# A change to a kernel

A Trainium2 kernel in Tile for eight cores. Each change is traced through the code before it is run; then its result is given, and at the end why.

## The inputs

From the reference program:

~~~python
kernel_name = 'mk_conv_preact_d1_conv_nchw512_2eafdf'
def setup_float32(seed: int = 0):
    np.random.seed(seed)
    _w = jnp.asarray
    def _rec_inputs():
        import jax
        import jax.numpy as jnp
        _gk = jax.random.key(0)
        x = -0.0002928 + 1 * jax.random.normal(jax.random.fold_in(_gk, 1), (8, 512, 32, 32), jnp.float32)
        return x
    x = _rec_inputs()
    def _L0_conv_setup():
        import jax, jax.numpy as jnp
        import numpy as np
        B, C1, C2, N, F, HEADS, E = (8, 512, 512, 2, 32, 4, 0.5)
        C = int(C2 * E)
        HD = C // HEADS
        BN_EPS = 0.001
        def conv2d(x, w, pad):
            return jax.lax.conv_general_dilated(x, w, (1, 1), [(pad, pad), (pad, pad)], dimension_numbers=('NCHW', 'OIHW', 'NCHW'))
        def bn_eval(x, p):
            g, b, m, v = p
            s = (g / jnp.sqrt(v + BN_EPS))[:, None, None]
            return (x - m[:, None, None]) * s + b[:, None, None]
        def cbs(x, w, p, pad):
            return jax.nn.silu(bn_eval(conv2d(x, w, pad), p))
        def bot_attention(x, qkv_w, rw, rh):
            b, c, h, w = x.shape
            hw = h * w
            qkv = conv2d(x, qkv_w, 0).reshape(b, 3, HEADS, HD, hw)
            q, k, v = (qkv[:, 0], qkv[:, 1], qkv[:, 2])
            r = (rw + rh).reshape(1, HEADS, HD, hw)
            logits = jnp.einsum('bhdi,bhdj->bhij', q, k + r) * HD ** (-0.5)
            a = jax.nn.softmax(logits, axis=-1)
            out = jnp.einsum('bhij,bhdj->bhdi', a, v)
            return out.reshape(b, c, h, w)
        key = jax.random.key(0)
        ks = iter(jax.random.split(key, 32))
        def nrm(shape, s=0.05):
            return jax.random.normal(next(ks), shape, jnp.float32) * s
        def bnp(cc):
            return jnp.stack([1.0 + 0.1 * jax.random.normal(next(ks), (cc,), jnp.float32), 0.1 * jax.random.normal(next(ks), (cc,), jnp.float32), 0.1 * jax.random.normal(next(ks), (cc,), jnp.float32), 0.5 + jax.random.uniform(next(ks), (cc,), jnp.float32)])
        return {'x': jax.random.normal(next(ks), (B, C1, F, F), jnp.float32), 'cv1_w': nrm((2 * C, C1, 1, 1)), 'cv1_bn': bnp(2 * C), 'cv2_w': nrm((C2, (2 + N) * C, 1, 1)), 'cv2_bn': bnp(C2), 'm_cv1_w': nrm((N, C, C, 3, 3)), 'm_cv1_bn': jnp.stack([bnp(C) for _ in range(N)]), 'm_qkv_w': nrm((N, 3 * C, C, 1, 1)), 'm_rw': jax.random.normal(next(ks), (N, 1, HEADS, HD, 1, F), jnp.float32), 'm_rh': jax.random.normal(next(ks), (N, 1, HEADS, HD, F, 1), jnp.float32), 'm_cv2_w': nrm((N, C, C, 1, 1)), 'm_cv2_bn': jnp.stack([bnp(C) for _ in range(N)])}
    _L0_conv_all = _L0_conv_setup()
    _L0_conv_in = {k: v for k, v in _L0_conv_all.items() if k in ('cv1_w', 'cv1_bn', 'cv2_w', 'cv2_bn', 'm_cv1_w', 'm_cv1_bn', 'm_qkv_w', 'm_rw', 'm_rh', 'm_cv2_w', 'm_cv2_bn', )}
    del _L0_conv_all
    return {
        "x": x,
        "L0_conv_cv1_w": _L0_conv_in["cv1_w"],
        "L0_conv_cv1_bn": _L0_conv_in["cv1_bn"],
        "L0_conv_cv2_w": _L0_conv_in["cv2_w"],
        "L0_conv_cv2_bn": _L0_conv_in["cv2_bn"],
        "L0_conv_m_cv1_w": _L0_conv_in["m_cv1_w"],
        "L0_conv_m_cv1_bn": _L0_conv_in["m_cv1_bn"],
        "L0_conv_m_qkv_w": _L0_conv_in["m_qkv_w"],
        "L0_conv_m_rw": _L0_conv_in["m_rw"],
        "L0_conv_m_rh": _L0_conv_in["m_rh"],
        "L0_conv_m_cv2_w": _L0_conv_in["m_cv2_w"],
        "L0_conv_m_cv2_bn": _L0_conv_in["m_cv2_bn"],
    }
def setup_inputs():
    return {k: jnp.asarray(v).astype(jnp.bfloat16) for k, v in setup_float32(0).items()}
~~~

## The kernel

This version passes the check below.

~~~python
from contextlib import ExitStack
import concourse.bass as bass
from concourse import mybir
from concourse.libnrt import PhysicalAddress
from concourse.masks import make_identity
from concourse.replica_groups import get_dma_mask_from_physical, logical_to_physical_core_id
BF = mybir.dt.bfloat16
F32 = mybir.dt.float32
ACT = mybir.ActivationFunctionType
ALU = mybir.AluOpType
ENG = mybir.EngineType
GROUPS = [list(range(8))]
def input_shard_spec():
    mesh = ("core_a", "core_b", "hbm")
    return {
        "x": (mesh, None, None, None),
        "L0_conv_m_cv1_w": ("core_a", "core_b", "hbm", None, None),
        "L0_conv_m_qkv_w": ("core_a", "core_b", "hbm", None, None),
        "L0_conv_m_cv2_w": ("core_a", "core_b", "hbm", None, None),
        "L0_conv_cv2_w": (("core_a", "core_b"), "hbm", None, None),
    }
def kernel(tc, ins, outs):
    with ExitStack() as es:
        K(tc, ins, outs[0], es).run()
class K:
    def __init__(self, tc, ins, out, es):
        self.tc, self.nc, self.ins, self.out, self.es = tc, tc.nc, ins, out, es
        pool = lambda name, bufs, **k: es.enter_context(tc.tile_pool(name=name, bufs=bufs, **k))
        self.cp = pool("cp", 1)
        self.pp = pool("pp", 2)
        PS = bass.MemoryType.PSUM
        self.psS = pool("psS", 2, space=PS)
        self.psA = pool("psA", 1, space=PS)
        self.psM = pool("psM", 3, space=PS)
        self.dr = pool("dr", 1, space=bass.MemoryType.DRAM)
    def pS(self, dt=F32, shape=(128, 2, 512)):
        return self.psS.tile(list(shape), dt, name="pS", tag="pS")
    def pA(self):
        return self.psA.tile([128, 4, 65], F32, name="pA", tag="pA")
    def pA_warm(self):
        return self.psA.tile([128, 512], F32, name="pA", tag="pA")
    def pM(self, dt=F32, shape=(128, 512)):
        return self.psM.tile(list(shape), dt, name="pM", tag="pM")
    def load(self):
        nc, cp, ins = self.nc, self.cp, self.ins
        self.x_sb = cp.tile([128, 4, 1024], BF, name="x_sb")
        xv = ins["x"][0].rearrange("(t p) h w -> p t (h w)", p=128)
        self.m1n = m1n = cp.tile([128, 1152], BF, name="m1n", tag="v", bufs=2)
        self.w1n = w1n = cp.tile([128, 4, 512], BF, name="w1n", tag="q", bufs=2)
        self.qkn = qkn = cp.tile([128, 3, 128], BF, name="qkn")
        self.m2n = m2n = cp.tile([128, 128], BF, name="m2n")
        self.c2n = c2n = cp.tile([128, 512], BF, name="c2n", tag="ship", bufs=2)
        self.bnn = bnn = cp.tile([64, 128], BF, name="bnn")
        self.rw = cp.tile([128, 2, 2, 32], BF, name="rw")
        self.rh = cp.tile([128, 2, 2, 32], BF, name="rh")
        nc.sync.dma_start(m1n[:], ins["L0_conv_m_cv1_w"][0].rearrange("o i a b -> o (i a b)"))
        for t in range(4):
            (nc.sync if t % 2 else nc.scalar).dma_start(self.x_sb[:, t], xv[:, t])
        nc.scalar.dma_start(w1n[:], ins["L0_conv_cv1_w"].rearrange("(t p) i a b -> p t (i a b)", p=128))
        nc.sync.dma_start(bnn[0:16], ins["L0_conv_cv1_bn"].rearrange("k (t p) -> (k t) p", p=128))
        nc.sync.dma_start(bnn[16:32], ins["L0_conv_cv2_bn"].rearrange("k (t p) -> (k t) p", p=128))
        nc.sync.dma_start(bnn[32:48], ins["L0_conv_m_cv1_bn"].rearrange("n k (t p) -> (n k t) p", p=128))
        nc.sync.dma_start(bnn[48:64], ins["L0_conv_m_cv2_bn"].rearrange("n k (t p) -> (n k t) p", p=128))
        nc.sync.dma_start(qkn[:], ins["L0_conv_m_qkv_w"][0].rearrange("(j o) i a b -> o j (i a b)", j=3))
        nc.sync.dma_start(m2n[:], ins["L0_conv_m_cv2_w"][0].rearrange("o i a b -> o (i a b)"))
        nc.sync.dma_start(c2n[:], ins["L0_conv_cv2_w"].rearrange("o i a b -> o (i a b)"))
        for n in range(2):
            nc.sync.dma_start(self.rw[:, n], ins["L0_conv_m_rw"][n].rearrange("z (t e) d a b -> (z e d) t (a b)", e=2))
            nc.sync.dma_start(self.rh[:, n], ins["L0_conv_m_rh"][n].rearrange("z (t e) d a b -> (z e d) t (a b)", e=2))
    def warm(self, n):
        for _ in range(n):
            self.nc.tensor.matmul(self.wps[:], self.wz[:, 0:128], self.wz[:], start=True, stop=True)
    def constants(self):
        nc, cp = self.nc, self.cp
        self.RC = cp.tile([128, 64], F32, name="RC")
        self.nrc = 0
        self.late = []
        self.step = 0
        self.ones = cp.tile([128, 16], BF, name="ones")
        nc.vector.memset(self.ones[:], 1.0)
        self.wz = cp.tile([128, 512], BF, name="wz", tag="z")
        nc.vector.memset(self.wz[:], 0.0)
        self.wps = self.pA_warm()
        self.ident = ident = cp.tile([128, 128], BF, name="ident")
        make_identity(nc, ident[:])
        self.gm = gm = cp.tile([128, 128], F32, name="gm", tag="ship", bufs=2)
        nc.gpsimd.memset(gm[:], 1.0 / 16.0)
        gm3 = gm[:].rearrange("p (a b) -> p a b", b=16)
        nc.gpsimd.affine_select(out=gm3, in_=gm3, compare_op=ALU.is_ge, fill=0.0, base=0,
                                pattern=[[-16, 8], [0, 16]], channel_multiplier=1)
        nc.gpsimd.affine_select(out=gm3, in_=gm3, compare_op=ALU.is_ge, fill=0.0, base=15,
                                pattern=[[16, 8], [0, 16]], channel_multiplier=-1)
        self.eps = cp.tile([128, 2], F32, name="eps")
        nc.vector.memset(self.eps[:, 0:1], 1e-5)
        nc.vector.memset(self.eps[:, 1:2], 1e-3)
        self.tiny = cp.tile([128, 1], F32, name="tiny")
        nc.scalar.activation(self.tiny[:], self.eps[:, 0:1], ACT.Sqrt)
        for y in self.yp:
            for r in (0, 33):
                nc.gpsimd.memset(y[:, :, r, :], 0.0)
                nc.gpsimd.memset(y[:, :, 1:33, r], 0.0)
        self.y0 = cp.tile([128, 2, 1024], BF, name="y0")
    def bn_transpose(self):
        self.pbn = self.pS(BF, (128, 64))
        self.nc.tensor.transpose(self.pbn[:], self.bnn[:], self.ident[0:64, 0:64])
    def bn_gather(self):
        nc, cp, pbn = self.nc, self.cp, self.pbn
        self.prm = prm = cp.tile([128, 4, 16], F32, name="prm")
        nc.vector.tensor_copy(prm[:, :, 0:8].rearrange("p k (a t) -> p a k t", a=2),
                              pbn[:, 0:32].rearrange("p (a k t) -> p a k t", a=2, k=4))
        for i in range(2):
            nc.vector.tensor_copy(prm[:, :, 8 + 4 * i:12 + 4 * i].rearrange("p k (n t) -> p n k t", n=2),
                                  pbn[:, 32 + 16 * i:48 + 16 * i].rearrange("p (n k t) -> p n k t", n=2, k=4))
        self.bnt = cp.tile([128, 16], F32, name="bntmp")
        nc.scalar.activation(self.bnt[:], prm[:, 3], ACT.Sqrt, bias=self.eps[:, 1:2])
    def bn_params(self):
        nc, cp = self.nc, self.cp
        g, b, m, v = (self.prm[:, k] for k in range(4))
        self.hs = hs = cp.tile([128, 16], F32, name="hs")
        self.hb = hb = cp.tile([128, 16], F32, name="hb")
        self.fs = fs = cp.tile([128, 16], F32, name="fs")
        self.fb = fb = cp.tile([128, 16], F32, name="fb")
        tmp = self.bnt
        nc.vector.reciprocal(tmp[:], tmp[:])
        nc.vector.tensor_tensor(fs[:], tmp[:], g, op=ALU.mult)
        nc.vector.tensor_tensor(tmp[:], fs[:], m, op=ALU.mult)
        nc.vector.tensor_tensor(fb[:], b, tmp[:], op=ALU.subtract)
        self.ns = ns = cp.tile([128, 16], F32, name="ns")
        nc.gpsimd.tensor_scalar(hs[:], fs[:], 0.5, 0.0, op0=ALU.mult, op1=ALU.add)
        nc.gpsimd.tensor_scalar(ns[:], fs[:], -0.5, 0.0, op0=ALU.mult, op1=ALU.add)
        nc.gpsimd.tensor_scalar(hb[:], fb[:], 0.5, 0.0, op0=ALU.mult, op1=ALU.add)
    def wino_weights(self):
        nc, pp = self.nc, self.pp
        w = self.m1n[:].rearrange("o (i a b) -> o b a i", a=3, b=3)
        t = pp.tile([128, 3, 128], F32, name="P", tag="P", bufs=5)
        self.u12 = u = pp.tile([128, 2, 3, 128], BF, name="P", tag="P", bufs=5)
        nc.gpsimd.tensor_tensor(t[:], w[:, 0], w[:, 2], op=ALU.add)
        nc.gpsimd.tensor_tensor(u[:, 0], t[:], w[:, 1], op=ALU.add)
        nc.gpsimd.tensor_tensor(u[:, 1], t[:], w[:, 1], op=ALU.subtract)
    def prep_weights(self, i):
        nc = self.nc
        if i == 0:
            w = self.m1n[:].rearrange("o (i a b) -> o b a i", a=3, b=3)
            blocks = [w[:, b, a] for b in (0, 2) for a in range(3)]
        elif i == 1:
            blocks = [self.u12[:, b, a] for b in range(2) for a in range(3)]
        else:
            blocks = [self.qkn[:, j] for j in range(3)] + [self.m2n[:]] + [self.c2n[:, 128 * k:128 * k + 128] for k in range(4)]
        nb = len(blocks)
        pw = self.pS(BF, (128, 16, 128))
        for b in range(nb):
            nc.tensor.transpose(pw[:, b], blocks[b], self.ident[:])
        if i == 1:
            nc.scalar.mul(self.mine[i], pw[:, 0:nb], 0.5)
        else:
            nc.scalar.copy(self.mine[i], pw[:, 0:nb])
    def send_weights(self, i):
        cc, every = self.cc, self.every
        inc = cc.remote_dma_broadcast_einops(every[i][:], self.mine[i].rearrange("p a b -> p (a b)"),
                                             remote_sem=cc.sems[i], repeat="R p f -> S p R f")
        return inc
    def w_conv(self, n, kt, j, dy, m):
        i, half = (0, j // 3) if j in (0, 3) else (1, j - 1)
        c = 128 * (3 * half + dy)
        return self.every[i][:, 4 * n + 2 * m + kt, c:c + 128]
    def w_qk(self, n, kt, j, m):
        ot = 2 * j + m
        return self.every[2][:, 4 * n + 2 * (ot // 3) + kt, 128 * (ot % 3):128 * (ot % 3) + 128]
    def w_v(self, n, kt):
        return self.every[2][:, 4 * n + 2 + kt, 128:384]
    def w_m2(self, n, kt, m):
        return self.every[2][:, 4 * n + 2 * m + kt, 384:512]
    def w_c2(self, kt, m):
        c = 512 + 128 * (kt % 4)
        return self.every[2][:, 2 * m + kt // 4, c:c + 128]
    def cv1_weights(self, kt):
        nc = self.nc
        pw = self.pM(BF, (128, 512))
        for ot in range(4):
            nc.tensor.transpose(pw[:, 128 * ot:128 * ot + 128], self.w1n[:, ot, 128 * kt:128 * kt + 128], self.ident[:])
        nc.scalar.copy(self.w1T[:, kt], pw[:])
    def gn_stats(self):
        nc, cp, x_sb = self.nc, self.cp, self.x_sb
        st = cp.tile([128, 3, 2, 6], F32, name="st")
        self.mv = mv = cp.tile([128, 4, 2], F32, name="mv")
        junk = cp.tile([128, 1024], BF, name="junk", tag="rr")
        self.sq = sq = cp.tile([128, 4], F32, name="sq")
        for t in (0, 1, 2):
            for h in range(2):
                nc.vector.bn_stats(st[:, t, h], x_sb[:, t, 512 * h:512 * h + 512])
            nc.vector.bn_aggr(mv[:, t], st[:, t].rearrange("p a b -> p (a b)"))
        nc.scalar.activation(junk[:], x_sb[:, 3], ACT.Identity, scale=1.0 / 1024, accum_out=mv[:, 3, 0:1])
        nc.scalar.activation(junk[:], x_sb[:, 3], ACT.Square, scale=1.0 / 32, accum_out=mv[:, 3, 1:2])
        nc.vector.tensor_mul(sq[:, 0:3], mv[:, 0:3, 0], mv[:, 0:3, 0])
        nc.vector.tensor_add(mv[:, 0:3, 1], mv[:, 0:3, 1], sq[:, 0:3])
    def gn_groups_mm(self):
        mv = self.mv
        self.pg = pg = self.pS(F32, (128, 4, 2))
        self.nc.tensor.matmul(pg[:].rearrange("p a b -> p (a b)"), self.gm[:], mv[:].rearrange("p a b -> p (a b)"), start=True, stop=True)
    def gn_groups(self):
        nc, cp = self.nc, self.cp
        sq, pg = self.sq, self.pg
        gst = cp.tile([128, 4, 2], F32, name="gst")
        self.gsc = gsc = cp.tile([128, 4], F32, name="gsc")
        self.gbi = gbi = cp.tile([128, 4], F32, name="gbi")
        nc.vector.tensor_copy(gst[:], pg[:])
        nc.vector.tensor_mul(sq[:], gst[:, :, 0], gst[:, :, 0])
        nc.vector.tensor_sub(gsc[:], gst[:, :, 1], sq[:])
        nc.scalar.activation(gsc[:], gsc[:], ACT.Sqrt, bias=self.eps[:, 0:1])
        self.bn_gather()
        nc.vector.reciprocal(gsc[:], gsc[:])
        nc.vector.scalar_tensor_tensor(gbi[:], gst[:, :, 0], -1.0, gsc[:], op0=ALU.mult, op1=ALU.mult)
    def gn_apply(self):
        nc = self.nc
        gsc, gbi = self.gsc, self.gbi
        self.xn = self.cp.tile([128, 4, 1024], BF, name="xn", tag="xn")
        for t in range(4):
            nc.vector.tensor_scalar(self.xn[:, t], self.x_sb[:, t], gsc[:, t:t + 1], gbi[:, t:t + 1], op0=ALU.mult, op1=ALU.add)
    def silu_act(self, dst, p, slot, key=None, folded=False):
        sc, bi = (2.0, 0.0) if folded else (self.fs[:, slot:slot + 1], self.fb[:, slot:slot + 1])
        self.nc.scalar.activation(dst, p, ACT.Silu, bias=bi, scale=sc)
    def silu(self, dst, p, slot, key=None, folded=False, slow=False):
        nc = self.nc
        n = 1
        for s in p.shape[1:]:
            n *= s
        self.flush(3)
        T = self.pp.tile([128, 512], F32, name="T", tag="T", bufs=6)
        v = lambda t: t[:, 0:n] if len(dst.shape) == 2 else t[:, 0:n].rearrange("p (r w) -> p r w", w=32)
        h = p
        if not folded:
            H = self.pp.tile([128, 512], F32, name="H", tag="H", bufs=3)
            nc.vector.tensor_scalar(H[:, 0:n], p, self.hs[:, slot:slot + 1], self.hb[:, slot:slot + 1], op0=ALU.mult, op1=ALU.add)
            h = v(H)
        stages = [lambda: nc.scalar.activation(T[:, 0:n], p if folded else H[:, 0:n], ACT.Tanh),
                  lambda: nc.vector.scalar_tensor_tensor(dst, v(T), 1.0, h, op0=ALU.add, op1=ALU.mult)]
        self.push(key, stages, slow)
    def silu2(self, dst, p, slot, extra, key=None, act=False, pool=False, part=None, slow=False):
        nc = self.nc
        Z = self.pp.tile([128, 2, 256], BF, name="Z", tag="Z", bufs=2)
        z = Z[:] if len(dst.shape) == 3 else Z[:].rearrange("p k (r w) -> p k r w", w=32)
        if act:
            for m in range(2):
                nc.scalar.activation(Z[:, m], p[:, m], ACT.Silu, bias=self.fb[:, slot + m:slot + m + 1], scale=self.fs[:, slot + m:slot + m + 1])
            nc.vector.tensor_tensor(dst, extra, z, op=ALU.add)
            return
        self.flush(3)
        T = self.pp.tile([128, 512], F32, name="T", tag="T", bufs=6)
        H = self.pp.tile([128, 512], F32, name="H", tag="H", bufs=3)
        for m in range(2):
            sc, bi = self.hs[:, slot + m:slot + m + 1], self.hb[:, slot + m:slot + m + 1]
            if part is None:
                nc.vector.tensor_scalar(H[:, 256 * m:256 * m + 256], p[:, m], sc, bi, op0=ALU.mult, op1=ALU.add)
            else:
                nc.vector.scalar_tensor_tensor(H[:, 256 * m:256 * m + 256], p[:, m], sc, part[:, m], op0=ALU.mult, op1=ALU.add)
        def finish():
            nc.vector.scalar_tensor_tensor(Z[:].rearrange("p k f -> p (k f)"), T[:], 1.0, H[:], op0=ALU.add, op1=ALU.mult)
            (nc.gpsimd if pool else nc.vector).tensor_tensor(dst, extra, z, op=ALU.add)
        self.push(key, [lambda: nc.scalar.activation(T[:], H[:], ACT.Tanh), finish], slow)
    def push(self, key, stages, slow):
        if not slow:
            stages.pop(0)()
        self.late.append((key, self.step, stages))
    def flush(self, keep=0):
        while len(self.late) > keep:
            for f in self.late.pop(0)[2]:
                f()
    def need(self, *keys):
        for x in self.late:
            if x[0] in keys:
                for f in x[2]:
                    f()
        self.late = [x for x in self.late if x[0] not in keys]
    def age(self):
        for x in self.late:
            if x[1] < self.step:
                x[2].pop(0)()
        self.late = [x for x in self.late if x[2]]
    def inner(self, i, k, r0, nr):
        return self.yp[i][:, k, 1 + r0:1 + r0 + nr, 1:33]
    def cv1(self, m, h):
        nc = self.nc
        p = self.pM()[:] if m < 2 or h else self.pS()[:, 0]
        for kt in range(4):
            nc.tensor.matmul(p, self.w1T[:, kt, 128 * m:128 * m + 128], self.xn[:, kt, 512 * h:512 * h + 512],
                             start=kt == 0, stop=kt == 3)
        if m < 2:
            self.silu(self.y0[:, m, 512 * h:512 * h + 512], p, m, key=f"c{h}", slow=True)
        else:
            self.silu_act(self.inner(0, m - 2, 16 * h, 16), p.rearrange("p (r w) -> p r w", w=32), m)
    def vtrans(self, n, r0, nr, kt=slice(0, 2), eng=("v", "v", "g", "g")):
        self.need(*(f"y{b}" for b in range(max(r0 - 1, 0) // 8, (r0 + nr - 2) // 8 + 1)))
        e = {"v": self.nc.vector, "g": self.nc.gpsimd}
        y = self.yp[n]
        d = [y[:, kt, r0:r0 + nr, k:k + 31:2] for k in range(4)]
        for g, j, x0, x1, op in zip(eng, (1, 2, 0, 3), (1, 2, 0, 1), (2, 1, 2, 3), (ALU.add,) + (ALU.subtract,) * 3):
            e[g].tensor_tensor(self.V[:, kt, j, r0:r0 + nr], d[x0], d[x1], op=op)
    def conv_half(self, c, pair):
        nc, pp = self.nc, self.pp
        n, m, r0, nr, silu = c["arg"]
        k = 16 * nr
        slot = 8 + 2 * n + m
        sc, nsc, bi = (t[:, slot:slot + 1] for t in (self.hs, self.ns, self.hb))
        p = c[pair] = self.pM()[:]
        for half, j in enumerate(pair):
            i = 0
            for kt in range(2):
                for dy in range(3):
                    nc.tensor.matmul(p[:, half * k:half * k + k], self.w_conv(n, kt, j, dy, m), self.V[:, kt, j, dy + r0:dy + r0 + nr],
                                     start=i == 0, stop=i == 5)
                    i += 1
        if pair == (1, 2):
            C = pp.tile([128, 256], F32, name="C", tag="C")
            T = c["T"] = pp.tile([128, 512], F32, name="T", tag="T", bufs=6)
            ev, od = (T[:, 0:2 * k].rearrange("p (a b) -> p b a", b=2)[:, i] for i in range(2))
            nc.vector.tensor_scalar(C[:, 0:k], p[:, 0:k], sc, bi, op0=ALU.mult, op1=ALU.add)
            nc.vector.scalar_tensor_tensor(ev, p[:, k:2 * k], sc, C[:, 0:k], op0=ALU.mult, op1=ALU.add)
            nc.vector.scalar_tensor_tensor(od, p[:, k:2 * k], nsc, C[:, 0:k], op0=ALU.mult, op1=ALU.add)
        if len(c) == 4:
            T, p = c["T"], c[0, 3]
            ev, od = (T[:, 0:2 * k].rearrange("p (a b) -> p b a", b=2)[:, i] for i in range(2))
            nc.vector.scalar_tensor_tensor(ev, p[:, 0:k], sc, ev, op0=ALU.mult, op1=ALU.add)
            nc.vector.scalar_tensor_tensor(od, p[:, k:2 * k], nsc, od, op0=ALU.mult, op1=ALU.add)
            silu(self.z[:, m, 32 * r0:32 * (r0 + nr)], T[:, 0:2 * k], slot, key="z", folded=True)
    def conv(self, n, m, r0, nr, silu):
        c = {"arg": (n, m, r0, nr, silu)}
        self.conv_half(c, (1, 2))
        self.conv_half(c, (0, 3))
    def new_z(self):
        self.z = self.cp.tile([128, 2, 1024], BF, name="z", tag="z")
    def new_part(self):
        self.part = self.cp.tile([128, 4, 4, 256], BF, name="part", tag="xn")
    def layer_tiles(self, n):
        cp, nc = self.cp, self.nc
        self.q = cp.tile([128, 2, 1024], BF, name="q", tag="q", bufs=2)
        self.kr = cp.tile([128, 2, 1024], BF, name="kr", tag="kr", bufs=2)
        self.v = cp.tile([128, 8, 4, 65], BF, name="v", tag="v", bufs=2)
        self.rr = cp.tile([128, 2, 32, 32], BF, name="rr", tag="rr")
        nc.gpsimd.memset(self.v[:, :, :, 64:65], 1.0)
        for k in range(2):
            nc.gpsimd.tensor_tensor(self.rr[:, k], self.rw[:, n, k].unsqueeze(1).to_broadcast([128, 32, 32]),
                                    self.rh[:, n, k].unsqueeze(2).to_broadcast([128, 32, 32]), op=ALU.add)
    def qk(self, n, h, j, m, act=False):
        self.need("z")
        nc = self.nc
        if n == 1 and self.new:
            (self.q, self.kr, self.v), self.new = self.new, None
        hs = slice(512 * h, 512 * h + 512)
        p = self.pM()
        for kt in range(2):
            nc.tensor.matmul(p[:], self.w_qk(n, kt, j, m), self.z[:, kt, hs], start=kt == 0, stop=kt == 1)
        if j == 1:
            nc.vector.tensor_tensor(self.kr[:, m, hs], p[:], self.rr[:, m].rearrange("p a b -> p (a b)")[:, hs], op=ALU.add)
        elif act:
            nc.scalar.copy(self.q[:, m, hs], p[:])
        else:
            nc.vector.tensor_copy(self.q[:, m, hs], p[:])
    def vproj(self, n, h, jg, act=False):
        self.need("z")
        nc = self.nc
        p = self.pM(F32, (128, 2, 256))
        j0 = 4 * h + 2 * jg
        for jj in range(2):
            for kt in range(2):
                nc.tensor.matmul(p[:, jj], self.z[:, kt, 128 * (j0 + jj):128 * (j0 + jj) + 128], self.w_v(n, kt),
                                 start=kt == 0, stop=kt == 1)
        (nc.scalar.copy if act else nc.vector.tensor_copy)(self.v[:, j0:j0 + 2, :, 0:64], p[:].rearrange("p a (h d) -> p a h d", d=64))
    def S(self, b, hp, u):
        nc = self.nc
        s = self.pS()
        for w in range(2):
            jt = 2 * u + w
            for e in range(2):
                nc.tensor.matmul(s[:, e, 256 * w:256 * w + 256], self.kr[64 * e:64 * e + 64, hp, 128 * jt:128 * jt + 128],
                                 self.q[64 * e:64 * e + 64, hp, 256 * b:256 * b + 256], start=True, stop=True)
        key = (b, hp, u // 2)
        if u % 2 == 0:
            self.P[key] = self.pp.tile([128, 2, 2, 512], BF, name="P", tag="P", bufs=5)
        nc.scalar.activation(self.P[key][:, u % 2], s[:], ACT.Exp, scale=0.125)
    def AV(self, b, hp, u):
        nc = self.nc
        if u == 0:
            self.a = self.pA()
        a, P = self.a, self.P[(b, hp, u // 2)]
        for w in range(2):
            jt = 2 * u + w
            for e in range(2):
                for it in range(2):
                    g, c = 2 * e + it, 256 * w + 128 * it
                    nc.tensor.matmul(a[:, g], P[:, u % 2, e, c:c + 128], self.v[:, jt, 2 * hp + e],
                                     start=jt == 0 and g == 0, stop=jt == 7 and g == 3)
        if u == 3:
            if hp == 0:
                self.P[(b,)] = self.pp.tile([128, 2, 256], BF, name="o", tag="o")
            rc = self.RC[:, self.nrc:self.nrc + 4]
            self.nrc += 4
            nc.vector.reciprocal(rc, a[:, :, 64])
            ov = self.P[(b,)][:, :, 128 * hp:128 * hp + 128].rearrange("p t (e d) -> p e t d", d=64)
            av = a[:, :, 0:64].rearrange("p (e t) d -> p e t d", e=2)
            rv = rc.rearrange("p (e t) -> p e t", e=2).unsqueeze(3).to_broadcast([128, 2, 2, 64])
            nc.vector.tensor_tensor(ov, av, rv, op=ALU.mult)
    def proj_t(self, b, act=False):
        nc = self.nc
        c0, nn = self.blocks[b]
        o = self.P[(b,)]
        ao = self.P[(b,)] = self.pp.tile([128, 2, 256], BF, name="a", tag="a")
        pt = self.pM(BF, (128, 2, 256))
        for ct in range(2):
            for it in range(nn // 128):
                nc.tensor.transpose(pt[:, ct, 128 * it:128 * it + 128], o[:, it, 128 * ct:128 * ct + 128], self.ident[:])
        (nc.scalar.copy if act else nc.vector.tensor_copy)(ao[:], pt[:])
    def proj_m(self, n, b, last=False, pool=False):
        nc = self.nc
        c0, nn = self.blocks[b]
        r0, nr = c0 // 32, nn // 32
        if n == 1 and b == 0:
            self.y3 = self.cp.tile([128, 2, 1024], BF, name="y3", tag="z")
        p = self.pM(F32, (128, 2, 256))
        for m in range(2):
            for kt in range(2):
                nc.tensor.matmul(p[:, m], self.w_m2(n, kt, m), self.P[(b,)][:, kt, 0:nn], start=kt == 0, stop=kt == 1)
        dst = self.yp[1][:, :, 1 + r0:1 + r0 + nr, 1:33] if n == 0 else self.y3[:, :, c0:c0 + nn].rearrange("p k (r w) -> p k r w", w=32)
        self.silu2(dst, p, 12 + 2 * n, self.yp[n][:, :, 1 + r0:1 + r0 + nr, 1:33], key=f"w{b}" if n else f"y{b}", act=last, pool=pool)
    def cv2_rhs(self, kt, c0, nn):
        if kt < 2:
            return self.y0[:, kt, c0:c0 + nn]
        if kt < 6:
            return self.inner((kt - 2) // 2, kt % 2, c0 // 32, nn // 32)
        return self.y3[:, kt - 6, c0:c0 + nn]
    def cv2_part(self, b, k):
        self.need(f"c{b // 2}", f"y{b}")
        nc = self.nc
        c0, nn = self.blocks[b]
        p = self.pM(F32, (128, 2, 256))
        for m in range(2):
            for kt in range(6):
                nc.tensor.matmul(p[:, m], self.w_c2(kt, 2 * k + m), self.cv2_rhs(kt, c0, nn), start=kt == 0, stop=kt == 5)
        if b == 3:
            nc.vector.tensor_copy(self.part[:, b, 2 * k:2 * k + 2], p[:])
            return
        for m in range(2):
            slot = 4 + 2 * k + m
            nc.vector.tensor_scalar(self.part[:, b, 2 * k + m], p[:, m], self.hs[:, slot:slot + 1], self.hb[:, slot:slot + 1],
                                    op0=ALU.mult, op1=ALU.add)
    def cv2(self, b, k, act=False, part=False, pool=True):
        self.need(f"c{b // 2}", f"y{b}", f"w{b}")
        nc = self.nc
        if k == 0:
            self.ship_sb[b] = self.cp.tile([128, 4, 256], BF, name="ship", tag="ship", bufs=2)
        c0, nn = self.blocks[b]
        p = self.pM(F32, (128, 2, 256))
        raw = part and b == 3
        if raw:
            nc.tensor.matmul(p[:].rearrange("p k f -> p (k f)"), self.ident[:], self.part[:, b, 2 * k:2 * k + 2].rearrange("p k f -> p (k f)"),
                             start=True, stop=False)
        for m in range(2):
            for kt in range(6 if part else 0, 8):
                nc.tensor.matmul(p[:, m], self.w_c2(kt, 2 * k + m), self.cv2_rhs(kt, c0, nn), start=kt == (6 if part and not raw else 0), stop=kt == 7 and (m == 1 or not raw))
        self.silu2(self.ship_sb[b][:, 2 * k:2 * k + 2], p, 4 + 2 * k, self.x_sb[:, 2 * k:2 * k + 2, c0:c0 + nn], key=f"out{b}", act=act, pool=pool, slow=pool and b > 0,
                   part=self.part[:, b, 2 * k:2 * k + 2] if part and not raw else None)
    def ship(self, b, m0, m1, sem):
        self.need(f"out{b}")
        tc, nc, cc = self.tc, self.nc, self.cc
        c0, nn = self.blocks[b]
        phys = logical_to_physical_core_id
        total = sum(get_dma_mask_from_physical(phys(r), phys(0)).bit_count() for r in range(1, 8))
        ov = self.out.rearrange("r (t p) h w -> p r t (h w)", p=128)
        gat = self.gat[b]
        f0, f1 = m0 * nn, m1 * nn
        sb = self.ship_sb[b]
        for arm in tc.SwitchCoreId([ENG.Pool, ENG.SP], n=128):
            r = arm.logical % 8
            if r:
                tgt = phys(arm.logical - r)
                pa = PhysicalAddress.from_phys(tgt, node_id=arm.pa.node_id)
                cc.remote_dma(gat[r - 1][:, f0:f1] if b < 1 else gat[:, r - 1, f0:f1], sb[:, m0:m1].rearrange("p t f -> p (t f)"), remote_sem=sem, pid=pa.pnc, routing_id=pa.rid,
                              dma_engine_mask=get_dma_mask_from_physical(arm.pa.phys, tgt))
            else:
                cols = slice(c0, c0 + nn)
                nc.sync.dma_start(ov[:, 0, m0:m1, cols], sb[:, m0:m1])
                gv = gat[:].rearrange("r p f -> p r f") if b < 1 else gat[:]
                cc.wait_inc(sem, total, acquire=[gat[:, :, f0:f1]])
                for m in range(m0, m1):
                    nc.sync.dma_start(ov[:, 1:8, m, cols], gv[:, :, m * nn:m * nn + nn])
    def run(self):
        tc, nc, cp = self.tc, self.nc, self.cp
        self.every = [cp.tile([128, 8, n * 128], BF, name=f"every{i}") for i, n in enumerate((6, 6, 8))]
        self.V = cp.tile([128, 2, 4, 34, 16], BF, name="V")
        mine = cp.tile([128, 20, 128], BF, name="mine", tag="kr", bufs=2)
        self.mine = [mine[:, 0:6], mine[:, 6:12], mine[:, 12:20]]
        self.flags = cp.tile([16, 8, 1], F32, name="flags")
        self.gat = [self.dr.tile([7, 128, 1024], BF, name=f"gat{b}") for b in range(1)] + [cp.tile([128, 7, 1024], BF, name=f"gat{b}") for b in range(1, 4)]
        self.blocks = [(256 * b, 256) for b in range(4)]
        self.yp = [cp.tile([128, 2, 34, 34], BF, name=f"yp{i}") for i in range(2)]
        order = {ENG.Pool, ENG.SP, ENG.PE}
        with ExitStack() as es:
            with tc.manual_schedule(engines=order | {ENG.Activation, ENG.DVE}):
                self.load()
                self.cc = es.enter_context(tc.collective(
                    replica_groups=GROUPS, sems=9,
                    shared_outs=[e[:] for e in self.every] + [g[:] for g in self.gat] + [self.flags[:]]))
                self.start()
            with tc.manual_schedule(engines=order | {ENG.Activation, ENG.DVE}):
                self.run_layers()
        unsafe = self.nc.values_load(self.any_flag[0:1, 0:1])
        with tc.If(unsafe != 0):
            with tc.collective(replica_groups=GROUPS, sems=5, shared_outs=[g[:] for g in self.gat]) as self.cc:
                self.redo()
    def start(self):
        nc, cc = self.nc, self.cc
        self.constants()
        self.w1T = self.cp.tile([128, 4, 512], BF, name="w1T", tag="v", bufs=2)
        self.warm(7)
        self.wino_weights()
        self.prep_weights(0)
        incs = [self.send_weights(0)]
        self.gn_stats()
        self.warm(5)
        self.prep_weights(1)
        self.gn_groups_mm()
        incs.append(self.send_weights(1))
        self.bn_transpose()
        self.gn_groups()
        for kt in range(4):
            self.cv1_weights(kt)
        nc.scalar.activation(self.tiny[:], self.bnt[:, 0:1], ACT.Silu)
        self.gn_apply()
        self.warm(3)
        self.bn_params()
        for m in (2, 3):
            for h in range(2):
                self.cv1(m, h)
                kt = slice(m - 2, m - 1)
                if h == 0:
                    self.vtrans(0, 0, 17, kt, "vvvg")
                else:
                    self.vtrans(0, 17, 17, kt, "vvgg" if m == 2 else "vvvg")
        self.prep_weights(2)
        incs.append(self.send_weights(2))
        self.layer_tiles(0)
        for i in range(3):
            cc.wait_inc(cc.sems[i], incs[i], acquire=[self.every[i][:]])
    def check_sums(self):
        nc, cp, cc = self.nc, self.cp, self.cc
        assert self.nrc == 64
        ok = cp.tile([128, 64], F32, name="ok")
        okm = cp.tile([128, 1], BF, name="okm")
        nc.vector.tensor_scalar(ok[:], self.RC[:], 1e-30, 1.0, op0=ALU.is_ge, op1=ALU.mult)
        nc.vector.scalar_tensor_tensor(ok[:], self.RC[:], 1e30, ok[:], op0=ALU.is_le, op1=ALU.mult)
        nc.vector.tensor_reduce(okm[:], ok[:], op=ALU.min, axis=mybir.AxisListType.X)
        p = self.pS(F32, (16, 1))
        nc.tensor.matmul(p[:], self.ones[:], okm[:], start=True, stop=True)
        flag = cp.tile([16, 1], F32, name="flag")
        nc.vector.tensor_scalar(flag[:], p[:], 127.5, 1.0, op0=ALU.is_lt, op1=ALU.mult)
        inc = cc.remote_dma_broadcast_einops(self.flags[:], flag[:], remote_sem=cc.sems[8], repeat="R p f -> S p R f")
        cc.wait_inc(cc.sems[8], inc, acquire=[self.flags[:]])
        self.any_flag = cp.tile([16, 1], mybir.dt.int32, name="any_flag")
        nc.vector.tensor_reduce(self.any_flag[:], self.flags[:, :, 0], op=ALU.max, axis=mybir.AxisListType.X)
    def attend_max(self, b):
        nc, pp = self.nc, self.pp
        c0, nn = self.blocks[b]
        o = self.P[(b,)] = pp.tile([128, nn // 128, 256], BF, name="o", tag="o")
        for h in range(4):
            hp, e = h // 2, h % 2
            rows = slice(64 * e, 64 * e + 64)
            for it in range(nn // 128):
                s = self.pS()
                for j in range(2):
                    nc.tensor.matmul(s[:, j], self.q[rows, hp, c0 + 128 * it:c0 + 128 * it + 128],
                                     self.kr[rows, hp, 512 * j:512 * j + 512], start=True, stop=True)
                mx = pp.tile([128, 1], F32, name="mx", tag="mx")
                sm = pp.tile([128, 1], F32, name="sm", tag="sm")
                nc.vector.tensor_reduce(mx[:], s[:].rearrange("p a b -> p (a b)"), op=ALU.max, axis=mybir.AxisListType.X)
                nc.vector.tensor_scalar(mx[:], mx[:], -0.125, 0.0, op0=ALU.mult, op1=ALU.add)
                w = pp.tile([128, 1024], BF, name="P", tag="P", bufs=5)
                wt = pp.tile([128, 8, 128], BF, name="P", tag="P", bufs=5)
                nc.scalar.activation(w[:], s[:].rearrange("p a b -> p (a b)"), ACT.Exp, bias=mx[:], scale=0.125, accum_out=sm[:])
                pt = self.pM(BF, (128, 8, 128))
                for jt in range(8):
                    nc.tensor.transpose(pt[:, jt], w[:, 128 * jt:128 * jt + 128], self.ident[:])
                nc.vector.tensor_copy(wt[:], pt[:])
                a = self.pA()
                for jt in range(8):
                    nc.tensor.matmul(a[:, 0, 0:64], wt[:, jt], self.v[:, jt, h, 0:64], start=jt == 0, stop=jt == 7)
                nc.vector.reciprocal(sm[:], sm[:])
                nc.vector.tensor_scalar(o[:, it, 64 * h:64 * h + 64], a[:, 0, 0:64], sm[:], 0.0, op0=ALU.mult, op1=ALU.add)
    def redo(self):
        self.cc.wait_entry_barrier(synchronizes=[g[:] for g in self.gat])
        for n in range(2):
            self.layer_tiles(n)
            self.P = {}
            self.new_z()
            self.vtrans(n, 0, 34)
            for m in range(2):
                for r0 in (0, 16):
                    self.conv(n, m, r0, 16, self.silu)
            for h in range(2):
                for m in range(2):
                    self.qk(n, h, 0, m)
                    self.qk(n, h, 1, m)
                    self.vproj(n, h, m)
            for b in range(4):
                self.attend_max(b)
                self.proj_t(b)
                self.proj_m(n, b)
        for b in range(4):
            for k in range(2):
                self.cv2(b, k)
            self.ship(b, 0, 4, self.cc.sems[b])
    ORDER = [(b, hp, w) for w in (0, 2) for b in (0, 1) for hp in (0, 1)] + [(b, hp, w) for b in (2, 3) for hp in (0, 1) for w in (0, 2)]
    AVS = {4: [(0, 0, 0)], 5: [(0, 0, 2), (0, 1, 0)], 6: [(0, 1, 2), (1, 0, 0)], 7: [(1, 0, 2), (1, 1, 0)], 8: [(1, 1, 2)]}
    AVS.update({9 + i: [(2 + i // 4, i // 2 % 2, 2 * (i % 2))] for i in range(8)})
    def steps(self, i0, i1, fill):
        for i in range(i0, i1):
            self.step += 1
            avs = list(self.AVS.get(i, ()))
            todo = list(fill.get(i, ())) + ["a"] * 2
            if "S0" not in todo:
                todo[0:0] = ["S0", "S1"]
            for f in todo:
                if f in ("S0", "S1"):
                    if i < 16:
                        b, hp, u = self.ORDER[i]
                        self.S(b, hp, u + (f == "S1"))
                    if f == "S1":
                        self.age()
                elif f != "a":
                    f()
                elif avs:
                    b, hp, u = avs.pop(0)
                    self.AV(b, hp, u)
                    self.AV(b, hp, u + 1)
    def next_layer(self, n):
        old = self.q, self.kr, self.v
        self.layer_tiles(n)
        self.new = self.q, self.kr, self.v
        self.q, self.kr, self.v = old
    def run_layers(self):
        cc, cp = self.cc, self.cp
        L = lambda f, *a, **k: (lambda: f(*a, **k))
        QK, VP, T, M = (lambda *a, f=f, **k: L(f, *a, **k) for f in (self.qk, self.vproj, self.proj_t, self.proj_m))
        CV1, PART, CV2, VT = (lambda *a, f=f, **k: L(f, *a, **k) for f in (self.cv1, self.cv2_part, self.cv2, self.vtrans))
        SHIP = lambda b: L(self.ship, b, 0, 4, cc.sems[3 + b])
        def XY(n, m, r0, nr):
            c = {"arg": (n, m, r0, nr, self.silu)}
            return L(self.conv_half, c, (1, 2)), L(self.conv_half, c, (0, 3))
        self.new_z()
        self.P = {}
        self.conv(0, 0, 0, 16, self.silu_act)
        self.conv(0, 1, 0, 16, self.silu_act)
        X0, Y0 = XY(0, 0, 16, 16)
        X1, Y1 = XY(0, 1, 16, 16)
        U0, W0 = XY(1, 0, 0, 15)
        U1, W1 = XY(1, 1, 0, 15)
        E0, F0 = XY(1, 0, 15, 8)
        E1, F1 = XY(1, 1, 15, 8)
        X0()
        self.qk(0, 0, 1, 0)
        self.qk(0, 0, 0, 0, act=True)
        a, s0, s1 = "a", "S0", "S1"
        self.steps(0, 17, {
            0: [QK(0, 0, 1, 1), QK(0, 0, 0, 1), Y0],
            1: [X1, VP(0, 0, 0)],
            2: [Y1],
            3: [CV1(0, 0), VP(0, 0, 1), QK(0, 1, 1, 0), QK(0, 1, 1, 1)],
            4: [a, VP(0, 1, 0), VP(0, 1, 1), QK(0, 1, 0, 0)],
            5: [a, QK(0, 1, 0, 1), a],
            6: [a, CV1(1, 0), T(0), a],
            7: [a, M(0, 0), a],
            8: [a, CV1(0, 1), T(1)],
            9: [s0, M(0, 1), s1, a, CV1(1, 1)],
            10: [VT(1, 0, 17, eng="vvgg"), a, L(self.next_layer, 1), self.new_part, PART(0, 0), self.new_z, U0],
            11: [a, W0],
            12: [a, U1, T(2, act=True)],
            13: [s0, M(0, 2), s1, a, W1, VT(1, 17, 8, eng="vvgg")],
            14: [a, PART(0, 1), E0],
            15: [F0, a, E1, F1],
            16: [a, PART(2, 0), T(3), QK(1, 0, 1, 0), QK(1, 0, 0, 0, act=True)]})
        self.ship_sb = {}
        old, self.P = self.P, {}
        def last_proj():
            new, self.P = self.P, old
            self.proj_m(0, 3)
            self.P = new
        X0, Y0 = XY(1, 0, 23, 9)
        X1, Y1 = XY(1, 1, 23, 9)
        self.steps(0, 17, {
            0: [QK(1, 0, 1, 1), QK(1, 0, 0, 1, act=True), last_proj, VP(1, 0, 0)],
            1: [VT(1, 25, 9, eng="vvgg"), VP(1, 0, 1), PART(2, 1)],
            2: [X0, Y0, X1, Y1],
            3: [PART(3, 0), QK(1, 1, 1, 0), QK(1, 1, 1, 1)],
            4: [a, VP(1, 1, 0), VP(1, 1, 1), QK(1, 1, 0, 0)],
            5: [a, QK(1, 1, 0, 1), a],
            6: [a, PART(3, 1), a, T(0)],
            7: [a, M(1, 0), a],
            8: [a, T(1), CV2(0, 0, part=True)],
            9: [M(1, 1), a, CV2(0, 1, part=True)],
            10: [a, PART(1, 0)],
            11: [SHIP(0), a, CV2(1, 0, part=True)],
            12: [a, CV2(1, 1), T(2, act=True)],
            13: [SHIP(1), s0, M(1, 2), s1, a],
            14: [a, CV2(2, 0, part=True, pool=False)],
            15: [CV2(2, 1, part=True, pool=False), s0, s1, a, SHIP(2)],
            16: [a, T(3)]})
        self.proj_m(1, 3, last=True)
        for k in range(2):
            self.cv2(3, k, act=True, part=True, pool=False)
            self.ship(3, 2 * k, 2 * k + 2, cc.sems[6 + k])
        self.check_sums()
~~~

## The check

Each version is built for the chip and then run in the instruction-level simulator with its race detector on. The run must end, and the outputs must be finite and agree with the reference within bounds. A version can fail by a data race, a semaphore race, a deadlock, NaN or inf, wrong values, a read of memory that it has not written, or a refusal by the build. The simulator fills memory that was never written with NaN and refuses most reads of bytes that still belong to an earlier tile. Tile gives a tile its slot at its first write; tiles of one tag take their slots in the order in which the code first writes them, while other ready work may be reordered; a deadlock over slots is found when the kernel is built. The race detector takes semaphore waits and drains, with what follows from them, as order. Queue order serves between TensorE's matmuls and transposes, except in the row-tile case below; on another engine it does not order a compute instruction's write after an earlier compute instruction's read, whatever the distance. It also counts as data races, when nothing orders them, two engines on one PSUM bank and 32-partition quadrant, reads included; two matmuls from different row tiles of one tiling mode into one bank and quadrant; and two Pool instructions in which different Q7 cores both read or both write the same 16 partitions, the cores being counted from each operand's start partition. A wait on an engine's compute instruction covers its earlier compute instructions. Most reads of SBUF or PSUM bytes last written under another tensor's name are refused, padding included.

## Change 1, to the kernel above

~~~diff
--- before.py
+++ after.py
@@ -225,11 +225,11 @@
         for s in p.shape[1:]:
             n *= s
         self.flush(3)
-        T = self.pp.tile([128, 512], F32, name="T", tag="T", bufs=6)
+        T = self.pp.tile([128, 512], F32, name="T", tag="T", bufs=5)
         v = lambda t: t[:, 0:n] if len(dst.shape) == 2 else t[:, 0:n].rearrange("p (r w) -> p r w", w=32)
         h = p
         if not folded:
-            H = self.pp.tile([128, 512], F32, name="H", tag="H", bufs=3)
+            H = self.pp.tile([128, 512], F32, name="H", tag="H", bufs=4)
             nc.vector.tensor_scalar(H[:, 0:n], p, self.hs[:, slot:slot + 1], self.hb[:, slot:slot + 1], op0=ALU.mult, op1=ALU.add)
             h = v(H)
         stages = [lambda: nc.scalar.activation(T[:, 0:n], p if folded else H[:, 0:n], ACT.Tanh),
@@ -245,8 +245,8 @@
             nc.vector.tensor_tensor(dst, extra, z, op=ALU.add)
             return
         self.flush(3)
-        T = self.pp.tile([128, 512], F32, name="T", tag="T", bufs=6)
-        H = self.pp.tile([128, 512], F32, name="H", tag="H", bufs=3)
+        T = self.pp.tile([128, 512], F32, name="T", tag="T", bufs=5)
+        H = self.pp.tile([128, 512], F32, name="H", tag="H", bufs=4)
         for m in range(2):
             sc, bi = self.hs[:, slot + m:slot + m + 1], self.hb[:, slot + m:slot + m + 1]
             if part is None:
@@ -311,7 +311,7 @@
                     i += 1
         if pair == (1, 2):
             C = pp.tile([128, 256], F32, name="C", tag="C")
-            T = c["T"] = pp.tile([128, 512], F32, name="T", tag="T", bufs=6)
+            T = c["T"] = pp.tile([128, 512], F32, name="T", tag="T", bufs=5)
             ev, od = (T[:, 0:2 * k].rearrange("p (a b) -> p b a", b=2)[:, i] for i in range(2))
             nc.vector.tensor_scalar(C[:, 0:k], p[:, 0:k], sc, bi, op0=ALU.mult, op1=ALU.add)
             nc.vector.scalar_tensor_tensor(ev, p[:, k:2 * k], sc, C[:, 0:k], op0=ALU.mult, op1=ALU.add)
@@ -456,10 +456,10 @@
         for m in range(2):
             for kt in range(6 if part else 0, 8):
                 nc.tensor.matmul(p[:, m], self.w_c2(kt, 2 * k + m), self.cv2_rhs(kt, c0, nn), start=kt == (6 if part and not raw else 0), stop=kt == 7 and (m == 1 or not raw))
-        self.silu2(self.ship_sb[b][:, 2 * k:2 * k + 2], p, 4 + 2 * k, self.x_sb[:, 2 * k:2 * k + 2, c0:c0 + nn], key=f"out{b}", act=act, pool=pool, slow=pool and b > 0,
+        self.silu2(self.ship_sb[b][:, 2 * k:2 * k + 2], p, 4 + 2 * k, self.x_sb[:, 2 * k:2 * k + 2, c0:c0 + nn], key=f"out{b}{k}", act=act, pool=pool, slow=pool and b > 0 and k == 0,
                    part=self.part[:, b, 2 * k:2 * k + 2] if part and not raw else None)
     def ship(self, b, m0, m1, sem):
-        self.need(f"out{b}")
+        self.need(*(f"out{b}{k}" for k in range(m0 // 2, m1 // 2)))
         tc, nc, cc = self.tc, self.nc, self.cc
         c0, nn = self.blocks[b]
         phys = logical_to_physical_core_id
@@ -497,7 +497,7 @@
             with tc.manual_schedule(engines=order | {ENG.Activation, ENG.DVE}):
                 self.load()
                 self.cc = es.enter_context(tc.collective(
-                    replica_groups=GROUPS, sems=9,
+                    replica_groups=GROUPS, sems=10,
                     shared_outs=[e[:] for e in self.every] + [g[:] for g in self.gat] + [self.flags[:]]))
                 self.start()
             with tc.manual_schedule(engines=order | {ENG.Activation, ENG.DVE}):
@@ -641,6 +641,7 @@
         QK, VP, T, M = (lambda *a, f=f, **k: L(f, *a, **k) for f in (self.qk, self.vproj, self.proj_t, self.proj_m))
         CV1, PART, CV2, VT = (lambda *a, f=f, **k: L(f, *a, **k) for f in (self.cv1, self.cv2_part, self.cv2, self.vtrans))
         SHIP = lambda b: L(self.ship, b, 0, 4, cc.sems[3 + b])
+        HALF = lambda k: L(self.ship, 2, 2 * k, 2 * k + 2, cc.sems[(5, 9)[k]])
         def XY(n, m, r0, nr):
             c = {"arg": (n, m, r0, nr, self.silu)}
             return L(self.conv_half, c, (1, 2)), L(self.conv_half, c, (0, 3))
@@ -692,15 +693,15 @@
             4: [a, VP(1, 1, 0), VP(1, 1, 1), QK(1, 1, 0, 0)],
             5: [a, QK(1, 1, 0, 1), a],
             6: [a, PART(3, 1), a, T(0)],
-            7: [a, M(1, 0), a],
+            7: [a, M(1, 0), PART(1, 0), a],
             8: [a, T(1), CV2(0, 0, part=True)],
             9: [M(1, 1), a, CV2(0, 1, part=True)],
-            10: [a, PART(1, 0)],
-            11: [SHIP(0), a, CV2(1, 0, part=True)],
-            12: [a, CV2(1, 1), T(2, act=True)],
-            13: [SHIP(1), s0, M(1, 2), s1, a],
+            10: [a, CV2(1, 0, part=True)],
+            11: [SHIP(0), a, CV2(1, 1)],
+            12: [a, SHIP(1), T(2, act=True)],
+            13: [s0, M(1, 2), s1, a],
             14: [a, CV2(2, 0, part=True, pool=False)],
-            15: [CV2(2, 1, part=True, pool=False), s0, s1, a, SHIP(2)],
+            15: [CV2(2, 1, part=True, pool=False), s0, s1, HALF(0), a, HALF(1)],
             16: [a, T(3)]})
         self.proj_m(1, 3, last=True)
         for k in range(2):
~~~

### Trace

1. The diff in order.
   - `silu`: tag `T` goes from 6 to 5 slots, tag `H` from 3 to 4.
   - `silu2`: the same two counts.
   - `conv_half`: its `T` also goes to 5.
   - `cv2`: the key becomes `out{b}{k}`; `slow` now also asks `k == 0`.
   - `ship`: `need` takes the keys for `k in range(m0 // 2, m1 // 2)`.
   - `run`: `sems=9` becomes 10.
   - `run_layers`: `HALF(k)` ships block 2 in two halves on sems 5 and 9.
   - Second `steps` table: `PART(1, 0)` moves to 7, `CV2(1, 0)` to 10, `CV2(1, 1)` to 11 and `SHIP(1)` to 12. `SHIP(2)` becomes two halves at 15.

2. Space. A `T` or `H` tile is 512 × 4 = 2048 B per partition. One `T` slot leaves and one `H` slot arrives, so the sum is unchanged. All three `T` sites say 5 and both `H` sites say 4, so no tag carries two counts.

3. Can five `T` slots deadlock? `run_layers` sits under `manual_schedule` on all engines, so a first write must not need a release that is coded later on the same queue. A folded `silu` entry holds two `T` tiles: `stages` reads `p` (the `c["T"]` tile) as `h`, plus its own `T`. The `conv_half` tile is also written before `flush(3)`. Live tiles must therefore be counted, not late entries.

4. First `steps` call.
   - X0 leaves 1 live; Y0 at 0 makes 2. `age` at step 1 runs the finish, leaving 0. X1 and Y1 likewise reach 2.
   - `CV1(0, 0)` at 3 is slow, so its `T` is first written by the Tanh in the next `age`.
   - Step 7: the Tanh of `CV1(1, 0)` gives 1 and `M(0, 0)` gives 2. Both finish in the `age` of 8.
   - Step 9: `M(0, 1)` writes one, then `age` writes the Tanh of `CV1(0, 1)`: 2 live. `CV1(1, 1)` adds a third `H`.
   - Step 10: `age` finishes two entries and writes one Tanh; U0 makes 2. Step 11: one finish, W0 makes 2.
   - Step 13: U1's tile, `M(0, 2)` and W1 make 3; `VT(1, 17, 8)` needs `y2`, back to 2.
   - Step 15: E0's tile is live; F0 makes 2, E1 3, F1 4. The `age` of 16 finishes both `z` entries.
   The peak is 4 of 5.

5. Second `steps` call.
   - `last_proj` gives 1, released in the `age` of 1. Step 2 runs X0, Y0, X1, Y1: 1, 2, 3, 4, released at 3.
   - Step 9: `M(1, 1)` and `CV2(0, 1)` make 2. Step 10: both finish; `CV2(1, 0)` is slow and writes only `H`.
   - Step 11: its Tanh gives 1; `CV2(1, 1)`, no longer slow, gives 2. Both finish at 12.
   - Steps 14 and 15: `out20` and `out21` give 2.
   The peak is again 4, and `H` never passes 3. The manual part fits in five slots.

6. `redo` never calls `age`. The four convs there push `z` entries of two `T` tiles each: after two convs 4 are live, the third conv's tile makes 5, and its Tanh needs a sixth slot. Does this lock? `redo` is outside both `manual_schedule` blocks, so ready work may move ahead. The first `z` finish needs only its own two `T` tiles and a free `z` slot, all ready by then. It runs on the vector engine while the Tanh waits, releasing two slots. The fourth conv is fed by the next finish in the same way. First-write order is kept, since the finish writes no `T`.

7. `H` in `redo`: `silu2` calls `flush(3)` before taking `H`, so at most 3 older ones plus the new one are held, 4 in all. `proj_m` can leave `w0` to `w3` pending; `cv2` then drains `w{b}` through `need`.

8. Keys. `ship(b, 0, 4)` gives range(0, 2), so both halves are flushed, in `run_layers` and in `redo`. `ship(2, 0, 2)` gives `out20`, `ship(2, 2, 4)` gives `out21`. For block 3, `act=True` returns before any push, so an empty match is right. No other line uses the old key.

9. Moved reads. `PART(1, 0)` at 7 reads `y0`, `yp[0]` and `yp[1]` at block 1, finished in the first phase (`need` on `c0`, `y1` finds nothing pending). It writes `part[:, 1, 0:2]` through DVE, before `CV2(1, 0)` at 10 reads it as `part`. `CV2(1, 0)` also reads `y3` block 1, whose `w1` finish was coded by the `age` at the head of 10. `CV2(1, 1)` has no `part`: it runs all eight `kt` and takes `hs` and `hb`, so its unwritten `part` slice is not read.

10. PSUM. `PART(1, 0)` at 7 takes one `pM` bank and its two `tensor_scalar` reads follow immediately, so the bank does not outlast the call. The number and order of `a` entries stay, so `AV`, the `pA` tile and the five `P` slots rotate as the code sets out.

11. `SHIP(1)` at 12: the `age` at the head of 12 pops `out10` and `out11`, both Pool additions into `ship_sb[1]`, then the copy out is issued. Tile tracks that producer. Each `Z` is written by DVE and read by Pool at partition start 0, so the same Pool cores serve them.

12. The halves. At 15, `CV2(2, 1)` pushes `out21` with the current step, so the `s1` ageing finishes only `out20`. `HALF(0)` sends `sb[:, 0:2]`, columns 0:512 of `gat[2]`. After an `AV`, `HALF(1)` finishes `out21` into `sb[:, 2:4]` and sends columns 512:1024. Does the DVE write meet the first copy's read? The byte ranges are disjoint. The output stores use `m` 0, 1 and then 2, 3, covering each channel tile once.

13. Semaphores. Weights use 0–2, `SHIP(0)` 3, `SHIP(1)` 4, the halves 5 and 9, block 3 uses 6 and 7, flags 8. Index 9 exists with `sems=10`. Each half has one remote copy per sender with the mask `total` counts, so each wait meets only its own seven senders. The Trainium skill warns that two DMAs in flight sharing one semaphore can satisfy a wait too early; separate indices avoid that. One more semaphore is small beside the 256 on the core, of which some are reserved.

14. Cross-core waiting: in `ship` only core 0 waits for arrivals, and the senders wait on nothing that core 0 does in that `ship` before their sends. The next mutual wait is the flags exchange after all ships. Pool on core 0 may stop sooner, but `M(1, 2)`, `CV2(2, *)` and `out21` finish on DVE. `ship_sb[2]` reuses a slot released by `SHIP(0)` at 11, coded well before.

15. Weighing: the riskiest point is the five-slot `T` ring, closed in the manual part by the count of 4 (F1 at step 15, Y1 at step 2) and in `redo` by the free order of ready finishes. The split shipment is closed by disjoint columns and its own semaphore. No fault is met; the forecast is a pass.

Verdict before the run: it passes the check (chance of passing: 88 in 100).

### Result

The version passed the check.

## Why change 1 passed

A near version deadlocked:

~~~text
concourse.bass_interp.DeadlockException: Deadlock detected!
Tile H_6278 (needed by I-6279, InstTensorScalarPtr from kernel.py::253) is waiting for a slot of tag 'H' (without tag= or offset=, a tile's tag is its name) of pool 'pp' (bufs=3); all of that tag's slots are held by H_5701, H_5968, H_6256.
Tile pM_6761 (needed by I-6762, InstMatmult from kernel.py::458) is waiting for a slot of tag 'pM' (without tag= or offset=, a tile's tag is its name) of pool 'psM' (bufs=3); all of that tag's slots are held by pM_6259, pM_6499, pM_6521.
If the tiles on a line above must be live at the same time, raise bufs= for their tag or give some of them another tag.
[cut]
~~~

From that version to this one:

~~~diff
--- before.py
+++ after.py
@@ -226,9 +226,9 @@
             n *= s
         self.flush(3)
-        T = self.pp.tile([128, 512], F32, name="T", tag="T", bufs=6)
+        T = self.pp.tile([128, 512], F32, name="T", tag="T", bufs=5)
         v = lambda t: t[:, 0:n] if len(dst.shape) == 2 else t[:, 0:n].rearrange("p (r w) -> p r w", w=32)
         h = p
         if not folded:
-            H = self.pp.tile([128, 512], F32, name="H", tag="H", bufs=3)
+            H = self.pp.tile([128, 512], F32, name="H", tag="H", bufs=4)
             nc.vector.tensor_scalar(H[:, 0:n], p, self.hs[:, slot:slot + 1], self.hb[:, slot:slot + 1], op0=ALU.mult, op1=ALU.add)
             h = v(H)
@@ -246,6 +246,6 @@
             return
         self.flush(3)
-        T = self.pp.tile([128, 512], F32, name="T", tag="T", bufs=6)
-        H = self.pp.tile([128, 512], F32, name="H", tag="H", bufs=3)
+        T = self.pp.tile([128, 512], F32, name="T", tag="T", bufs=5)
+        H = self.pp.tile([128, 512], F32, name="H", tag="H", bufs=4)
         for m in range(2):
             sc, bi = self.hs[:, slot + m:slot + m + 1], self.hb[:, slot + m:slot + m + 1]
@@ -312,5 +312,5 @@
         if pair == (1, 2):
             C = pp.tile([128, 256], F32, name="C", tag="C")
-            T = c["T"] = pp.tile([128, 512], F32, name="T", tag="T", bufs=6)
+            T = c["T"] = pp.tile([128, 512], F32, name="T", tag="T", bufs=5)
             ev, od = (T[:, 0:2 * k].rearrange("p (a b) -> p b a", b=2)[:, i] for i in range(2))
             nc.vector.tensor_scalar(C[:, 0:k], p[:, 0:k], sc, bi, op0=ALU.mult, op1=ALU.add)
~~~

The tight place is block 1 of `redo`. At `cv2(1, 1)` the list `late` holds `w2`, `w3` and `out10`; `flush(3)` keeps all three, so the new `H` is a fourth. `bufs=4` gives it a slot.

In the near version `H_5701`, `H_5968` and `H_6256` fit `w2`, `w3` and `out10` (likely). From `pM_6259` to `H_6278`, the ids fit the sixteen matmuls of `cv2(1, 1)` plus `Z` and `T`. None of the three could be released, because tiles of one tag are first written in code order, a rule given with the task.

`slow=pool and b > 0 and k == 0` emits the Tanh of `out11` inside `cv2(1, 1)`, while that of `out10` waits for `need` in `ship`. `T` of `out11` therefore comes first, and it needs `H_6278`. The finishes of `w2` and `w3` are coded after `ship(1)`, so their `Z` tiles come behind those of `out10` and `out11`. The `pM_6761` line follows from `pM_6259` not being evacuated (likely).

With `bufs=3` the kernel before the change was protected by `slow=pool and b > 0` for both `k`: `out10` ran its Tanh and finish before any stage of `out11`. Five `T` slots suffice here: `w2`, `w3`, `out11` and `out10` take four.

On a chip. No chip run of this version is shown, and a pass in the simulator leaves that open.

The trace in hindsight. Step 7 decided it: three older `H` tiles plus a new one, four in all, equal to `bufs=4`. It did not see why a fourth was required: the Tanh order of `out10` and `out11` under the new `slow`, and the `Z` order that holds `w2` and `w3` back. Step 6 looked at `T` order only for the convs.

Step 14 is false in "Pool on core 0 may stop sooner": `cc.wait_inc` executes nothing and holds no engine by default; later accesses of the acquired `gat` columns wait, here copies on `nc.sync`.

The pass settles the five `T` slots, the split shipment and semaphore index 9 for this checker.

To carry over. When a change makes one of two paired entries run its first stage early, list the first-write order of every tag those stages write, on the fallback path too, and count the slots still held when a later-coded finish is barred by that order.
